# A change to a kernel

A Trainium2 kernel in raw Bass. Each change is traced through the code before it is run; then its result is given, and at the end why.

## The inputs

From the reference program:

~~~python
kernel_name = 'mk_audio_tower_d2_tok_audfeat256_r4_0c0dd4'
~~~

The reference program's inputs, by name, type and shape:

~~~text
x: float32 [64, 375, 16]
L0_tok_W: float32 [64, 256]
L0_tok_b: float32 [64]
L0_tok_gamma: float32 [64]
L0_tok_beta: float32 [64]
L0_attn_Wq: float32 [64, 64]
L0_attn_Wk: float32 [32, 64]
L0_attn_Wv: float32 [32, 64]
L0_attn_Wo: float32 [64, 64]
L0_ffn_gate_w: float32 [64, 8]
L0_ffn_gate_b: float32 [8]
L0_ffn_W1: float32 [8, 64, 128]
L0_ffn_b1: float32 [8, 128]
L0_ffn_W2: float32 [8, 128, 64]
L0_ffn_b2: float32 [8, 64]
L1_attn_x_mix: float32 [6, 64]
L1_attn_W_r: float32 [64, 64]
L1_attn_W_k: float32 [64, 64]
L1_attn_W_v: float32 [64, 64]
L1_attn_W_o: float32 [64, 64]
L1_attn_A_w: float32 [64, 64]
L1_attn_B_w: float32 [64, 64]
L1_attn_b_w: float32 [64]
L1_attn_A_a: float32 [64, 64]
L1_attn_B_a: float32 [64, 64]
L1_attn_b_a: float32 [64]
L1_attn_A_g: float32 [64, 128]
L1_attn_B_g: float32 [128, 64]
L1_attn_k_k: float32 [64]
L1_attn_k_a: float32 [64]
L1_attn_r_k: float32 [64]
L1_attn_gn_w: float32 [64]
L1_attn_gn_b: float32 [64]
L1_ffn_route_id: int32 [64]
L1_ffn_Wi: float32 [128, 64]
L1_ffn_bi: float32 [128]
L1_ffn_Wr: float32 [2, 16, 128, 128]
L1_ffn_br: float32 [2, 16, 128]
L1_ffn_Ws: float32 [2, 1, 128, 128]
L1_ffn_bs: float32 [2, 1, 128]
L1_ffn_Wo: float32 [64, 128]
L1_ffn_bo: float32 [64]
~~~

## The kernel

This version passes the check below. Parts that the changes do not touch are left out, as marked.

~~~python
import numpy as np
import concourse.bass as bass
from concourse import mybir
from contextlib import ExitStack
B, S_IN, F_IN = 64, 375, 16
PATCH, STRIDE, D = 16, 8, 64
T = (S_IN - PATCH) // STRIDE + 1
NH, NKV, HD = 8, 4, 8
E, HID = 8, 128
NR = 16
NL = 2
C = 4
PP = B // 2 // C
W = PP * T
LEVELS = (2, 4, 8, 16)
DECAY = -0.6065306597126334
SS_SCALE = 2.0 ** 20
NEG = -1.0e30
GROUPS = [
    [("tokA", 64), ("tokB", 64), ("mean", 128), ("vecs", 36)],
    [("wq", 128), ("wqr", 128), ("wk", 128), ("wkr", 128), ("wv", 2 * NKV * HD), ("cosq", T), ("sinq", T),
     ("cosk", T), ("sink", T), ("headmask", NH), ("identf", 128), ("wo", 128)],
# ... lines 23 to 28 left out
COL, GROUP_OF, N_CONST = {}, {}, 0
GROUP_RANGE = []
# ... lines 31 to 37 left out
VECS = ["tok_b", "gamma", "beta", "b_w", "b_a", "k_k", "k_a", "r_k", "gn_w", "gn_b", "bi", "bo",
        "eps_ln", "eps_gn", "zero", "ten_ln2", "mix0", "mix1", "mix2", "mix3", "mix4", "mix5", "eidx", "shared",
        "cw_mid", "cw_low", "rb_mid", "rb_low", "feat0", "feat1", "tok0", "tok1", "tok", "early0", "early1"]
H_, N_ = 0, W
def slot(i):
    return i * W
QBD_, KX_, VD_ = 5 * W, 8 * W, 16 * W
PB_ = VD_ + PP * 2 * NKV * 18
PT_ = PB_ + 512
XT_ = PT_ + 512
CH = T + 1
M4_, L_, TT_, U_, Y_ = slot(11), slot(9), slot(3), slot(19), slot(3)
KR_, X_, VT_, LT_, TB_, SA_ = ((slot(1), slot(17)), (slot(5), slot(7)), (slot(1), slot(17)), (slot(10), slot(15)),
                               (slot(5), slot(7)), (slot(5), slot(19)))
WG1_ = slot(19) + PP * D
ARENA = WG1_ + 2 * PP * 128
CW_ = slot(13) + 160
SEMS = """rb_steps r_steps g_steps cst0 cst1 cst2 cst3 cst4 cst_bf ids psum0 init oneka rb_split
# ... lines 56 to 58 left out
attT_mm attT wo_mm h1
gate_mm g_sub g_exp cw cwT_mm c_hi c_r c_mid cwT b2_mm b2_add
hid_mm gelu y_mm cwb y_mul acc
delta xi xa xi_late rk_mm rk vw_mm vw aw_mm aw_aa aw_sg ab_mm ab g_hid g_sig gg_mm gg cs ep em kk0 kk_sq kk_mm kk_cl kk_ln kk_rs
kk bt0 bt tk kp kt kr1 krr krb bon0 bon_mm bon vt_mm vt vd_hi
m_mm m_ev lv1 tt1 ltb ttb lt32 sab x_mm x_ev t_mm t_ev u_mm u_ev y_mm2 y_ev z_mm z_ev w_mm sa o_mm o_ev
gn_a bonb gn_g ro_mm h3 f_mm f_relu r_mm r_relu fo_mm fo out_done""".split()
LNS = ["lt", "l1", "l2", "l3", "gn", "l4"]
SEMS += [f"x{c}" for c in range(C)] + [f"wg{l}_{c}" for l in range(NL) for c in range(C)]
LAG = 2
def schedule():
    order = []
    def stage(*steps):
        for name, i in steps:
            order.extend((name, i, c) for c in range(C))
    def norm(k):
        stage(("mean", k), ("var", k))
    stage(("tok", 0))
    norm(0)
    norm(1)
    stage(("q", 0), ("k", 0), ("v", 0), ("s", 0), ("e", 0))
    units = [(i, c) for i in range(PP) for c in range(C)]
    for n in range(len(units) + LAG):
        if n < len(units):
            i, c = units[n]
            order.append(("t", i, c))
            if i < PP - 1:
                order.append(("s", i + 1, c))
        if n >= LAG:
            i, c = units[n - LAG]
            order.append(("pv", i, c))
        if 1 <= n <= len(units):
            i, c = units[n - 1]
            if i < PP - 1:
                order.append(("e", i + 1, c))
    stage(("attT", 0), ("wo", 0))
    norm(2)
    stage(("gate", 0))
    order.append(("top2", 0, 0))
    stage(("hid", 0), ("cwT", 0), ("cw2", 0), ("b2", 0), ("y", 0))
    for i in range(1, E):
        stage(("hid", i), ("y", i))
    norm(3)
    for c in range(C + 1):
        if c < C:
            order += [("mixes", 0, c), ("rk", 0, c)]
        if c:
            order.append(("vw", 0, c - 1))
    stage(("aw", 0), ("ab", 0), ("gh", 0), ("gg", 0), ("kk", 0), ("bon", 0), ("kb", 0), ("m", 0), ("m", 1),
          ("vt", 0))
    for i in range(len(LEVELS)):
        stage(("lx", i), ("lt", i))
    stage(("u", 0), ("y2", 0), ("z", 0), ("w", 0), ("o", 0))
    norm(4)
    stage(("ro", 0))
    norm(5)
    stage(("f", 0), ("r", 0), ("r", 1), ("fo", 0))
    return order
ORDER = schedule()
COUNT = {}
for _name, _i, _c in ORDER:
    COUNT[_name, _i, _c] = 1 + sum(1 for key in COUNT if key[0] == _name)
def audio_tower(nc, xT, consts, masks_bf, route, wr, out):
    fp32, bf16, i32 = mybir.dt.float32, mybir.dt.bfloat16, mybir.dt.int32
    ALU, ACT, AX = mybir.AluOpType, mybir.ActivationFunctionType, mybir.AxisListType
    ctx = ExitStack()
    with ctx:
        def sb(name, shape, dt):
            return ctx.enter_context(nc.sbuf_tensor(name, shape, dt))
        sem = {n: ctx.enter_context(nc.semaphore(n)) for n in SEMS}
        K = sb("K", [128, N_CONST], fp32)
        KB = sb("KB", [128, 128 + T + E * 128], bf16)
# ... lines 131 to 140 left out
        PS = ctx.enter_context(nc.psum_tensor("PS", [128, 2 * C, 512], fp32))
        def k(name, lo=0, hi=None, p0=0, p1=128):
            o, w = COL[name]
            return K[p0:p1, o + lo:o + (w if hi is None else hi)]
        def vec(name):
            o = COL["vecs"][0] + VECS.index(name)
            return K[:, o:o + 1]
        def a(c, off, n=W, p0=0, p1=128):
            return arena[p0:p1, c, off:off + n]
        def pair(ap, t=T):
            return ap.rearrange("q (p t) -> q p t", t=t)
        def bank(c, b, n=W, lo=0, p0=0, p1=128):
            return PS[p0:p1, 2 * c + b, lo:lo + n]
        def both(c, n=W):
            return PS[:, 2 * c:2 * c + 2, 0:n]
        def over_pairs(ap, n=PP):
            return ap.unsqueeze(1).broadcast_to([ap.shape[0], n, ap.shape[1]])
        def half(c, off, j, lo, n, rows=T):
            return arena[64 * j:64 * j + rows, c, off + lo:off + lo + n]
        def halves(ap):
            return ap.rearrange("q (b w) -> q b w", b=2)
        def to_bank(c, b, n, j, i, rows):
            return PS[64 * j:64 * j + rows, 2 * c + b, n * i:n * i + n]
        def m2(c):
            return a(c, M4_, 4 * W).rearrange("q (p u t) -> q p u t", u=4, t=T)[:, :, 2, :]
        def values_of(c, hh):
            vd = a(c, VD_, PP * 2 * NKV * 18, 64 * hh, 64 * hh + 64)
            to = vd.rearrange("q (p j g u) -> q p j g u", j=2, g=NKV, u=18)[:, :, :, :, 9 * hh:9 * hh + HD]
            ones = vd.rearrange("q (r u) -> q r u", u=18)[:, :, 9 * hh + HD]
            return to, ones, [bank(c, j, PP * NKV * HD, 0, 64 * hh, 64 * hh + 64).rearrange(
                "q (p g d) -> q p g d", g=NKV, d=HD) for j in range(2)]
        def gate(r, n=C * PP * E):
            return a(0, slot(14) + C * PP * E * r, n)
        def part_bf(c, i):
            return a(c, slot(i), W // 2).bitcast(bf16)
        rtmp = a(0, ARENA - 4 * B, 4 * B, 0, 1).rearrange("q (r b) -> q r b", b=B)
        identb, maskb, selb = KB[:, 0:128], KB[:, 128:128 + T], KB[:, 128 + T:]
        LN_EXP = "natural_log_exp_and_others"
        NORM_SLOTS = {p: (slot(2), slot(3)) for p in LNS}
        NORM_SLOTS["gn"] = (slot(10), slot(17))
        block = ctx.enter_context(nc.Block())
        @block.sync
        def _(sp):
            def load_consts(g):
                lo, hi = GROUP_RANGE[g]
                sp.dma_start(K[:, lo:hi], consts[:, lo:hi]).then_inc(sem[f"cst{g}"], 16)
# ... lines 187 to 189 left out
            sp.dma_start(rid[:], route[0:1, :]).then_inc(sem["ids"], 16)
            sp.dma_start(ridb[:], route[0:1, :].broadcast_to([3 * (NR + 1), B])).then_inc(sem["ids"], 16)
            load_consts(1)
            sp.dma_start(KB[:], masks_bf).then_inc(sem["cst_bf"], 16)
# ... lines 194 to 208 left out
            for c in range(C):
                sp.wait_ge(sem["fo"], c + 1)
                sp.dma_start(out[:, c * W:(c + 1) * W], a(c, slot(6))).then_inc(sem["out_done"], 16)
            sp.wait_ge(sem["out_done"], 16 * C)
        @block.gpsimd
        def _(pool):
# ... lines 215 to 219 left out
            def shared_plus_identity():
                pool.wait_ge(sem["cst4"], 16)
                pool.wait_ge(sem["cst1"], 16)
                for l in range(NL):
                    ws = k("Ws", 128 * l, 128 * l + 128)
                    g.tensor_tensor(ws, ws, k("identf"), ALU.add).then_inc(sem["wsI"], 1)
            def add_shared(l, c):
                pool.wait_ge(sem["wsI"], l + 1)
                pool.wait_ge(sem[f"wg{l}_{c}"], 16 * 2 * PP)
                w = WG0[:, 2 * PP * c:2 * PP * (c + 1), :] if l == 0 else a(c, WG1_, 2 * PP * 128).rearrange(
                    "q (b n) -> q b n", n=128)
                shared = k("Ws", 128 * l, 128 * l + 128).unsqueeze(1).broadcast_to([128, 2 * PP, 128])
                g.tensor_tensor(w, w, shared, ALU.add).then_inc(sem["wsum"], 1)
            for name, i, c in ORDER:
                n = COUNT[name, i, c]
                if name == "q":
                    pool.wait_ge(sem["q_mul"], n)
                    g.tensor_tensor(a(c, slot(2)), a(c, slot(2)), a(c, slot(3)), ALU.add).then_inc(sem["q_sum"], 1)
                elif name == "k":
                    pool.wait_ge(sem["k_mul"], n)
                    g.tensor_tensor(a(c, slot(4)), a(c, slot(4)), a(c, PT_), ALU.add).then_inc(sem["k_sum"], 1)
                elif name == "s":
                    pool.wait_ge(sem["k_sum"], COUNT["k", 0, c])
                    g.tensor_tensor(a(c, KX_ + i * W).rearrange("q (h t) -> q h t", t=T),
                                    a(c, slot(4) + i * T, T).unsqueeze(1).broadcast_to([128, NH, T]),
                                    k("headmask").unsqueeze(2).broadcast_to([128, NH, T]), ALU.mult).then_inc(sem["kx"], 1)
                    if (i, c) == (PP - 1, C - 1):
                        shared_plus_identity()
# ... lines 248 to 260 left out
                    pool.wait_ge(sem["kk"], n)
# ... lines 262 to 266 left out
                elif name == "m":
# ... lines 268 to 275 left out
                    tt2 = a(c, TT_ + 2 * p0 * T, W).rearrange("q (p t) -> q p t", t=2 * T)
                    g.tensor_tensor(tt2, tt2, over_pairs(k("eye2"), PP // 2), ALU.add).then_inc(sem["tt1"], 1)
                elif name == "lx" and i == 0:
                    add_shared(1, c)
# ... lines 280 to 283 left out
        def _(act):
            s = nc.scalar
            loaded = [None]
            def tables(name):
                if loaded[0] != name:
                    s.preload_act_table_set(name)
                    loaded[0] = name
            tables(LN_EXP)
            act.wait_ge(sem["cst0"], 16)
            for name, i, c in ORDER:
# ... lines 294 to 301 left out
                elif name == "var":
# ... lines 303 to 305 left out
                    s.activation(a(c, sq), bank(c, 1), ACT.Ln,
                                 bias=vec("eps_gn" if LNS[i] == "gn" else "eps_ln")).then_inc(sem["ln_log"], 1)
                    act.wait_ge(sem["ln_log"], n)
                    s.activation(a(c, sq), a(c, sq), ACT.Exp, scale=-0.5).then_inc(sem["ln_rs"], 1)
                elif name == "q":
                    if c == 0:
# ... lines 312 to 325 left out
                elif name == "e":
                    pb = a(c, PB_, 512).rearrange("q (h t) -> q h t", t=64)[:, :, 0:T]
                    tables(LN_EXP)
                    act.wait_ge(sem["s_sub"], COUNT["s", i, c])
                    s.activation(pb, pb, ACT.Exp).then_inc(sem["s_exp"], 1)
                elif name == "t":
                    act.wait_ge(sem["pt_mm"], n)
                    s.copy(a(c, PT_, 512).rearrange("q (r t) -> q r t", t=64)[:, :, 0:T],
                           bank(c, 1, 512).rearrange("q (r t) -> q r t", t=64)[:, :, 0:T]).then_inc(sem["pt_ev"], 1)
                elif name == "attT":
                    act.wait_ge(sem["attT_mm"], n)
                    s.copy(a(c, slot(4)), bank(c, 0)).then_inc(sem["attT"], 1)
                elif name == "top2":
                    tables(LN_EXP)
                    act.wait_ge(sem["g_sub"], n)
                    s.activation(gate(0), gate(0), ACT.Exp).then_inc(sem["g_exp"], 1)
                elif name == "cwT":
                    act.wait_ge(sem["cwT_mm"], n)
                    s.copy(part_bf(c, 10), bank(c, 1)).then_inc(sem["c_hi"], 1)
                elif name == "cw2":
                    act.wait_ge(sem["c_r"], n)
                    s.copy(part_bf(c, 11), a(c, slot(5))).then_inc(sem["c_mid"], 1)
                elif name == "hid":
                    tables("gelu_and_others")
                    act.wait_ge(sem["hid_mm"], n)
                    s.activation(halves(a(c, slot(6), 2 * W)), both(c), ACT.Gelu,
                                 bias=k("b1", i, i + 1)).then_inc(sem["gelu"], 1)
                elif name == "y":
                    act.wait_ge(sem["y_mm"], n)
# ... lines 355 to 360 left out
                elif name == "rk":
                    act.wait_ge(sem["rk_mm"], n)
                    s.copy(halves(a(c, slot(9), 2 * W)), both(c)).then_inc(sem["rk"], 1)
                elif name == "vw":
                    tables("sigmoid_and_others")
                    act.wait_ge(sem["vw_mm"], n)
                    s.copy(a(c, slot(11)), bank(c, 0))
                    s.activation(a(c, slot(12)), bank(c, 1), ACT.Tanh).then_inc(sem["vw"], 1)
                    act.wait_ge(sem["kk0"], n)
                    s.activation(a(c, slot(4)), a(c, slot(3)), ACT.Square).then_inc(sem["kk_sq"], 1)
# ... lines 371 to 374 left out
                elif name == "ab":
                    tables("sigmoid_and_others")
                    act.wait_ge(sem["ab_mm"], n)
                    s.activation(a(c, slot(15)), bank(c, 0), ACT.Sigmoid, bias=vec("b_a")).then_inc(sem["ab"], 1)
                elif name == "gh":
                    tables("sigmoid_and_others")
                    act.wait_ge(sem["g_hid"], n)
                    s.activation(halves(a(c, slot(16), 2 * W)), both(c), ACT.Sigmoid).then_inc(sem["g_sig"], 1)
                elif name == "gg":
                    act.wait_ge(sem["gg_mm"], n)
                    s.copy(a(c, slot(16)), bank(c, 0)).then_inc(sem["gg"], 1)
                elif name == "kk":
                    tables(LN_EXP)
                    act.wait_ge(sem["cs"], n)
                    s.activation(a(c, slot(13)), a(c, slot(12)), ACT.Exp, scale=DECAY).then_inc(sem["ep"], 1)
                    act.wait_ge(sem["kp"], n)
                    s.activation(a(c, slot(14)), a(c, slot(12)), ACT.Exp, scale=-DECAY).then_inc(sem["em"], 1)
                    act.wait_ge(sem["kk_cl"], n)
                    s.activation(a(c, slot(4)), a(c, slot(4)), ACT.Ln, scale=SS_SCALE).then_inc(sem["kk_ln"], 1)
# ... lines 394 to 408 left out
                elif name == "vt":
                    act.wait_ge(sem["vt_mm"], n)
                    for j in range(2):
                        last = s.activation(a(c, VT_[j], 512), bank(c, 0, 512), ACT.Copy, scale=vec(f"tok{j}"))
                    last.then_inc(sem["vt"], 1)
                    act.wait_ge(sem["bon"], n)
                    s.activation(a(c, slot(8)), a(c, slot(8)), ACT.Identity, bias=vec("gn_b")).then_inc(sem["bonb"], 1)
                elif name == "lt" and i == len(LEVELS) - 1:
# ... lines 417 to 448 left out
        def _(dve):
# ... lines 450 to 469 left out
            def split_biases():
                rows = 3 * (NR + 1)
                dve.wait_ge(sem["cst4"], 16)
                rb = k("Rb", 0, NL * 128, 0, rows)
                hi, out_ = rb_split[:, 0, :], rb_split[:, 1, :]
                v.tensor_copy(hi, rb).then_inc(sem["rb_steps"], 1)
                dve.wait_ge(sem["rb_steps"], 1)
                v.scalar_tensor_tensor(out=rb, in0=hi, scalar=vec("rb_mid")[0:rows, :], in1=rb, op0=ALU.mult,
                                       op1=ALU.add).then_inc(sem["rb_steps"], 1)
                dve.wait_ge(sem["rb_steps"], 2)
                v.tensor_copy(hi, rb).then_inc(sem["rb_steps"], 1)
                dve.wait_ge(sem["rb_steps"], 3)
                v.scalar_tensor_tensor(out=out_, in0=hi, scalar=vec("rb_low")[0:rows, :], in1=rb, op0=ALU.mult,
                                       op1=ALU.add).then_inc(sem["rb_split"], 1)
            route_ids()
            small = PP * E
            for name, i, c in ORDER:
# ... lines 487 to 492 left out
                elif name == "var":
# ... lines 494 to 497 left out
                    if LNS[i] == "lt":
                        dve.wait_ge(sem["ln_out"], n)
                        v.tensor_scalar(a(c, H_), a(c, dst), vec("gamma"), vec("beta"), ALU.mult,
                                        ALU.add).then_inc(sem["h0"], 1)
                    if LNS[i] == "gn":
                        dve.wait_ge(sem["ln_out"], n)
                        dve.wait_ge(sem["bonb"], c + 1)
                        v.scalar_tensor_tensor(out=a(c, dst), in0=a(c, dst), scalar=vec("gn_w"), in1=a(c, slot(8)),
                                               op0=ALU.mult, op1=ALU.add).then_inc(sem["gn_a"], 1)
                    if LNS[i] == "l3":
                        d, x = pair(a(c, slot(2))), pair(a(c, N_))
# ... lines 509 to 529 left out
                    v.tensor_copy(ones, vec("tok")[0:64, :].broadcast_to([64, PP * 2 * NKV]))
                    for j in range(2):
                        last = v.tensor_scalar(to[:, :, j], source[j], vec("tok")[0:64, :], None, ALU.mult)
# ... lines 533 to 541 left out
                elif name == "pv":
                    o = bank(c, 1, 512).rearrange("q (g u) -> q g u", g=NKV)[:, :, T:T + 18].rearrange(
                        "q g (h u) -> q g h u", u=HD + 1)
                    rec = orec[:, c, :].rearrange("q (g h) -> q g h", h=2).unsqueeze(3)
                    dve.wait_ge(sem["pv_mm"], n)
                    v.reciprocal(rec, o[:, :, :, HD:HD + 1]).then_inc(sem["o_rec"], 1)
                    dve.wait_ge(sem["o_rec"], n)
                    v.tensor_tensor(a(c, slot(2) + i * D, D).rearrange("q (g h d) -> q g h d", h=2, d=HD),
                                    o[:, :, :, 0:HD], rec.broadcast_to([128, NKV, 2, HD]), ALU.mult).then_inc(sem["att"], 1)
                    if (i, c) == (PP // 2, 0):
                        split_biases()
                elif name == "wo":
                    dve.wait_ge(sem["wo_mm"], n)
                    v.tensor_tensor(a(c, H_), a(c, H_), bank(c, 1), ALU.add).then_inc(sem["h1"], 1)
                elif name == "top2":
                    dve.wait_ge(sem["cst2"], 16)
                    dve.wait_ge(sem["gate_mm"], C)
                    steps = [0]
                    def step(instruction):
                        steps[0] += 1
                        instruction.then_inc(sem["g_steps"], 1)
                        dve.wait_ge(sem["g_steps"], steps[0])
                    def rows(r):
                        return gate(r).rearrange("q (r e) -> q r e", e=E)
                    def chunks(ap):
                        return ap.rearrange("q (c p e) -> q c p e", c=C, e=E)
                    def wide(ap):
                        return ap.unsqueeze(2).broadcast_to([128, C * PP, E])
                    prob, equal, first, rest = rows(0), rows(1), rows(2), rows(3)
                    top = gate(4, C * PP)
                    desc = k("desc").unsqueeze(1).broadcast_to([128, C * PP, E])
                    logits = PS.rearrange("q (c b) n -> q c b n", b=2)[:, :, 0, 0:small].rearrange(
                        "q c (p e) -> q c p e", e=E)
                    step(v.tensor_tensor(chunks(gate(0)), logits,
                                         k("gb").unsqueeze(1).unsqueeze(1).broadcast_to([128, C, PP, E]), ALU.add))
                    step(v.tensor_reduce(top, prob, AX.X, ALU.max))
                    v.tensor_tensor(prob, prob, wide(top), ALU.subtract).then_inc(sem["g_sub"], 1)
                    dve.wait_ge(sem["g_exp"], 1)
                    step(v.tensor_reduce(top, prob, AX.X, ALU.add))
                    step(v.reciprocal(top, top))
                    step(v.tensor_tensor(prob, prob, wide(top), ALU.mult))
                    for source, taken in ((prob, first), (rest, equal)):
                        step(v.tensor_reduce(top, source, AX.X, ALU.max))
                        step(v.tensor_tensor(equal, source, wide(top), ALU.is_equal))
                        step(v.tensor_tensor(equal, equal, desc, ALU.mult))
                        step(v.tensor_reduce(top, equal, AX.X, ALU.max))
                        step(v.tensor_tensor(taken, equal, wide(top), ALU.is_equal))
                        if taken is first:
                            step(v.scalar_tensor_tensor(out=rest, in0=first, scalar=-2.0, in1=prob, op0=ALU.mult,
                                                        op1=ALU.add))
                    step(v.tensor_tensor(equal, equal, first, ALU.add))
                    for cc in range(C):
                        def thrice(r):
                            return gate(r)[:, cc * small:(cc + 1) * small].rearrange(
                                "q (p e) -> q p e", e=E).unsqueeze(2).broadcast_to([128, PP, 3, E])
                        v.tensor_tensor(a(cc, CW_, 3 * small).rearrange("q (p r e) -> q p r e", r=3, e=E), thrice(1),
                                        thrice(0), ALU.mult).then_inc(sem["cw"], 1)
                elif name == "cwT":
                    dve.wait_ge(sem["c_hi"], n)
                    v.scalar_tensor_tensor(out=a(c, slot(5)), in0=part_bf(c, 10), scalar=vec("cw_mid"), in1=bank(c, 1),
                                           op0=ALU.mult, op1=ALU.add).then_inc(sem["c_r"], 1)
                elif name == "cw2":
                    dve.wait_ge(sem["c_mid"], n)
                    v.scalar_tensor_tensor(out=part_bf(c, 12), in0=part_bf(c, 11), scalar=vec("cw_low"),
                                           in1=a(c, slot(5)), op0=ALU.mult, op1=ALU.add).then_inc(sem["cwT"], 1)
                elif name == "b2":
                    dve.wait_ge(sem["b2_mm"], n)
                    v.tensor_tensor(a(c, H_), a(c, H_), bank(c, 0), ALU.add).then_inc(sem["b2_add"], 1)
                elif name == "y":
                    dve.wait_ge(sem["cwb"], n)
# ... lines 612 to 614 left out
                elif name == "rk":
                    if c == 0:
                        dve.wait_ge(sem["cst3"], 16)
                        dve.wait_ge(sem["oneka"], 1)
                    dve.wait_ge(sem["rk"], n)
                    v.tensor_scalar(a(c, slot(3)), a(c, slot(10)), vec("k_k"), None, ALU.mult).then_inc(sem["kk0"], 1)
                elif name == "aw":
# ... lines 622 to 624 left out
                    v.tensor_tensor_scan(a(c, slot(12)), k("reset"), a(c, slot(14)), 0.0, ALU.mult,
                                         ALU.add).then_inc(sem["cs"], 1)
                elif name == "gh":
                    dve.wait_ge(sem["ab"], n)
                    dve.wait_ge(sem["cs"], n)
                    v.tensor_scalar(a(c, slot(14)), a(c, slot(15)), vec("k_a"), oneka[:], ALU.mult,
                                    ALU.add).then_inc(sem["tk"], 1)
                    dve.wait_ge(sem["tk"], n)
                    v.tensor_tensor(a(c, slot(10)), a(c, slot(10)), a(c, slot(14)), ALU.mult).then_inc(sem["kp"], 1)
# ... lines 634 to 642 left out
                elif name == "kb":
                    dve.wait_ge(sem["em"], n)
                    v.tensor_tensor(a(c, slot(7)), a(c, slot(10)), a(c, slot(14)), ALU.mult).then_inc(sem["kt"], 1)
                    dve.wait_ge(sem["kk_rs"], n)
                    v.tensor_tensor(a(c, slot(3)), a(c, slot(3)), a(c, slot(4)), ALU.mult).then_inc(sem["kk"], 1)
                    dve.wait_ge(sem["kk"], n)
                    for j in range(2):
                        kr = a(c, KR_[j], 2 * W).rearrange("q (p u t) -> q p u t", u=2, t=T)
# ... lines 651 to 656 left out
                elif name == "bon":
                    dve.wait_ge(sem["bon_mm"], n)
                    v.scalar_tensor_tensor(out=a(c, slot(8)), in0=bank(c, 1), scalar=float(D), in1=a(c, slot(11)),
                                           op0=ALU.mult, op1=ALU.mult).then_inc(sem["bon"], 1)
                elif name == "m":
                    dve.wait_ge(sem["m_mm"], n)
# ... lines 663 to 677 left out
                                    level.unsqueeze(2).broadcast_to([128, 2, PP, T]), ALU.mult).then_inc(sem["x_ev"], 1)
# ... lines 679 to 697 left out
                                           op1=ALU.add).then_inc(sem["fo"], 1)
        @block.tensor
        def _(pe):
            def mm(o, l, r, start=True, stop=True):
                return nc.tensor.matmul(o, l, r, start=start, stop=stop)
            def m4(c, p, u):
                return a(c, M4_ + (4 * p + u) * T, T)
            def tt(c, p, u):
                return a(c, TT_ + (2 * p + u) * T, T)
# ... lines 707 to 709 left out
            for name, i, c in ORDER:
# ... lines 711 to 723 left out
                    mm(bank(c, 0), k("mean"), a(c, src)).then_inc(sem["ln_mean"], 1)
                elif name == "var":
                    pe.wait_ge(sem["ln_sq"], COUNT["mean", i, c])
                    mm(bank(c, 1), k("mean"), a(c, NORM_SLOTS[LNS[i]][1])).then_inc(sem["ln_var"], 1)
                elif name == "q":
                    if c == 0:
                        pe.wait_ge(sem["cst1"], 16)
                    pe.wait_ge(sem["ln_out"], COUNT["var", 1, c])
                    mm(bank(c, 0), k("wq"), a(c, N_))
                    mm(bank(c, 1), k("wqr"), a(c, N_)).then_inc(sem["q_mm"], 1)
# ... lines 734 to 757 left out
                elif name == "t":
                    pe.wait_ge(sem["s_exp"], COUNT["e", i, c])
                    if i:
                        pe.wait_ge(sem["att"], COUNT["pv", i - 1, c])
                    for g in range(NKV):
                        last = nc.tensor.transpose(bank(c, 1, 128, 128 * g), a(c, PB_ + 128 * g, 128), k("identf"))
# ... lines 764 to 772 left out
                elif name == "attT":
                    pe.wait_ge(sem["att"], COUNT["pv", PP - 1, c])
                    for p, j in pairs:
                        last = mm(bank(c, 0, T, p * T, 64 * j, 64 * j + 64), a(c, slot(2) + p * D, D),
                                  k("identf", 64 * j, 64 * j + T))
                    last.then_inc(sem["attT_mm"], 1)
                elif name == "wo":
                    pe.wait_ge(sem["attT"], n)
                    mm(bank(c, 1), k("wo"), a(c, slot(4))).then_inc(sem["wo_mm"], 1)
                elif name == "gate":
                    if c == 0:
                        pe.wait_ge(sem["cst2"], 16)
                    pe.wait_ge(sem["ln_out"], COUNT["var", 2, c])
                    for p, j in pairs:
                        last = mm(to_bank(c, 0, E, j, p, T), a(c, N_ + p * T, T), k("gw", j * E, j * E + E))
                    last.then_inc(sem["gate_mm"], 1)
                elif name == "cwT":
                    pe.wait_ge(sem["cw"], n)
                    pe.wait_ge(sem["gelu"], COUNT["hid", 0, c])
                    for p, j in pairs:
                        last = mm(to_bank(c, 1, T, j, p, 3 * E), a(c, CW_ + 3 * p * E, 3 * E), k("identf", 64 * j, 64 * j + T))
                    last.then_inc(sem["cwT_mm"], 1)
                elif name == "b2":
                    pe.wait_ge(sem["c_r"], n)
                    mm(bank(c, 0), k("b2"), a(c, slot(5))).then_inc(sem["b2_mm"], 1)
                elif name == "hid":
                    if i == 0:
                        pe.wait_ge(sem["g_steps"], 1)
                    else:
                        pe.wait_ge(sem["y_mul"], COUNT["y", i - 1, c])
                    for j in range(2):
                        last = mm(bank(c, j), k("w1", i * HID, i * HID + HID, 64 * j, 64 * j + 64), half(c, N_, j, 0, W, 64))
                    last.then_inc(sem["hid_mm"], 1)
                elif name == "y":
                    if i == 0:
                        pe.wait_ge(sem["cwT"], n)
                        pe.wait_ge(sem["b2_add"], n)
                    pe.wait_ge(sem["gelu"], n)
                    for j in range(2):
                        mm(bank(c, 0, W, 0, 64 * j, 64 * j + 64), k("w2", i * D, i * D + D), a(c, slot(6 + j)))
                    mm(bank(c, 1), selb[:, i * 128:i * 128 + 128], part_bf(c, 12)).then_inc(sem["y_mm"], 1)
                elif name == "rk":
                    if c == 0:
                        pe.wait_ge(sem["cst3"], 16)
                    pe.wait_ge(sem["xi"], 4 * n)
                    mm(bank(c, 0), k("Wr"), a(c, slot(3)))
                    mm(bank(c, 1), k("Wk"), a(c, slot(5))).then_inc(sem["rk_mm"], 1)
                elif name == "vw":
                    pe.wait_ge(sem["rk"], n)
                    mm(bank(c, 0), k("Wvf"), a(c, slot(6)))
                    mm(bank(c, 1), k("Aw"), a(c, slot(4))).then_inc(sem["vw_mm"], 1)
                elif name == "aw":
                    pe.wait_ge(sem["xi_late"], n)
                    pe.wait_ge(sem["vw"], n)
                    mm(bank(c, 0), k("Aa"), a(c, slot(7)))
                    mm(bank(c, 1), k("Bw"), a(c, slot(12))).then_inc(sem["aw_mm"], 1)
# ... lines 829 to 831 left out
                elif name == "gh":
                    pe.wait_ge(sem["ab"], n)
                    pe.wait_ge(sem["aw_sg"], n)
                    for j in range(2):
# ... lines 836 to 842 left out
                elif name == "kk":
                    pe.wait_ge(sem["kk_sq"], n)
                    mm(bank(c, 1), k("mean"), a(c, slot(4))).then_inc(sem["kk_mm"], 1)
                elif name == "bon":
                    pe.wait_ge(sem["bon0"], n)
                    pe.wait_ge(sem["kk_cl"], n)
                    mm(bank(c, 1), k("mean"), a(c, slot(8))).then_inc(sem["bon_mm"], 1)
                elif name == "m":
                    if i == 0:
                        for ready in ("bt", "kt", "krb", "kr1", "bon"):
                            pe.wait_ge(sem[ready], COUNT["kk", 0, c])
                    else:
                        pe.wait_ge(sem["m_ev"], COUNT["m", 0, c])
# ... lines 856 to 870 left out
                elif name == "lx":
                    if i == 0:
                        pe.wait_ge(sem["tt1"], COUNT["m", 1, c])
                        pe.wait_ge(sem["ltb"], COUNT["m", 1, c])
                        pe.wait_ge(sem["vt"], COUNT["vt", 0, c])
                    else:
                        pe.wait_ge(sem["t_ev"], COUNT["lt", i - 1, c])
                    for p, j in pairs:
                        last = mm(to_bank(c, 0, T, j, p, T), a(c, LT_[j] + p * T, T), tt(c, p, 0))
                    last.then_inc(sem["x_mm"], 1)
                elif name == "lt":
                    pe.wait_ge(sem["x_ev"], n)
                    for p in range(PP):
                        if i < len(LEVELS) - 1:
                            lo = (p % 4) * 2 * T
                            for j in range(2):
                                last = mm(PS[64 * j:64 * j + T, 2 * c + p // 4, lo:lo + T], tt(c, p, 1),
                                          a(c, X_[j] + p * T, T))
                            for j in range(2):
                                last = mm(PS[64 * j:64 * j + T, 2 * c + p // 4, lo + T:lo + 2 * T],
                                          a(c, X_[j] + p * T, T), tt(c, p, 1))
# ... lines 892 to 895 left out
                elif name == "u":
                    pe.wait_ge(sem["t_ev"], COUNT["lt", len(LEVELS) - 1, c])
                    for p, j in pairs:
                        last = mm(to_bank(c, 0, D, j, p, T), m4(c, p, 0), a(c, VT_[j] + p * D, D))
# ... lines 900 to 930 left out
                elif name == "f":
                    if c == 0:
                        pe.wait_ge(sem["cst4"], 16)
                        pe.wait_ge(sem["r_oh"], 1)
                        pe.wait_ge(sem["rb_split"], 1)
                    pe.wait_ge(sem["ln_out"], COUNT["var", 5, c])
                    for j in range(2):
                        last = mm(bank(c, j), k("Wi", 0, 128, 64 * j, 64 * j + 64), half(c, N_, j, 0, W, 64))
                    last.then_inc(sem["f_mm"], 1)
                elif name == "r":
                    if i == 0:
                        pe.wait_ge(sem["f_relu"], c + 1)
                    else:
                        pe.wait_ge(sem["r_relu"], COUNT["r", 0, c])
                    pe.wait_ge(sem["wsum"], n)
                    src = slot(2 if i == 0 else 4)
                    for j in range(2):
                        mm(pair(bank(c, j)), rb_split[:, 1, 128 * i:128 * i + 128],
                           oneh[:, 32 * j + PP * c:32 * j + PP * c + PP].unsqueeze(2).broadcast_to([3 * (NR + 1), PP, T]),
                           stop=False)
                    for j in range(2):
                        for p in range(PP):
                            b = PP * j + p
                            for lo in range(0, 128, 32):
# ... lines 955 to 963 left out
def shape_constants():
# ... lines 965 to 969 left out
    cos = np.tile(np.cos(emb).T, (2 * NH, 1)).astype(np.float32)
    sin = np.tile(np.sin(emb).T, (2 * NH, 1)).astype(np.float32)
    sign = np.tile(np.where(np.arange(HD) < HD // 2, -1.0, 1.0), 2 * NH)[:, None].astype(np.float32)
# ... lines 973 to 980 left out
    z["desc"] = np.tile(float(E) - np.arange(E)[None, :], (128, 1))
    z["reset"] = np.tile((np.arange(W) % T != 0)[None, :], (128, 1))
# ... lines 983 to 998 left out
def kernel(**inputs):
# ... lines 1000 to 1005 left out
    def bd(m):
        o = np.zeros((128, 2 * m.shape[1]), np.float32)
        o[:64, :m.shape[1]] = m
        o[64:, m.shape[1]:] = m
        return o
    def dup(m):
        return np.concatenate([m, m], 0)
# ... lines 1013 to 1016 left out
    cst.update(
        tokA=wt[:, :128].T, tokB=wt[:, 128:].T, wq=bd(wq.T), wqr=bd(wq[rot].T), wk=bd(wk.T), wkr=bd(wk[rot].T),
        wv=bd(inp["L0_attn_Wv"].T), wo=bd(inp["L0_attn_Wo"].T), gw=bd(inp["L0_ffn_gate_w"]),
        gb=np.tile(inp["L0_ffn_gate_b"][None], (128, 1)), b1=inp["L0_ffn_b1"].T,
# ... lines 1021 to 1027 left out
    b2 = np.zeros((128, 128), np.float32)
# ... lines 1029 to 1072 left out
    args = [nc.dram_tensor(n, v.shape, _mybir.dt.from_np(v.dtype), kind="ExternalInput").ap() for n, v in arrays.items()]
    args.append(nc.dram_tensor("out", (128, C * W), _mybir.dt.float32, kind="ExternalOutput").ap())
# ... lines 1075 to 1079 left out
~~~

## The check

Each version is built for the chip and then run in the instruction-level simulator with its race detector on. The run must end, and the outputs must be finite and agree with the reference within bounds. A version can fail by a data race, a semaphore race, a deadlock, NaN or inf, wrong values, a read of memory that it has not written, or a refusal by the build. The simulator fills memory that was never written with NaN and refuses most reads of bytes that still belong to an earlier tile. The race detector takes semaphore waits and drains, with what follows from them, as order. Queue order serves between TensorE's matmuls and transposes, except in the row-tile case below; on another engine it does not order a compute instruction's write after an earlier compute instruction's read, whatever the distance. It also counts as data races, when nothing orders them, two engines on one PSUM bank and 32-partition quadrant, reads included; two matmuls from different row tiles of one tiling mode into one bank and quadrant; and two Pool instructions in which different Q7 cores both read or both write the same 16 partitions, the cores being counted from each operand's start partition. A wait on an engine's compute instruction covers its earlier compute instructions. Most reads of SBUF or PSUM bytes last written under another tensor's name are refused, padding included.

## Change 1, to the kernel above

~~~diff
--- before.py
+++ after.py
@@ -66,54 +66,84 @@
 LNS = ["lt", "l1", "l2", "l3", "gn", "l4"]
 SEMS += [f"x{c}" for c in range(C)] + [f"wg{l}_{c}" for l in range(NL) for c in range(C)]
 LAG = 2
+TOP2_STEPS = 17
 def schedule():
-    order = []
-    def stage(*steps):
-        for name, i in steps:
-            order.extend((name, i, c) for c in range(C))
-    def norm(k):
-        stage(("mean", k), ("var", k))
-    stage(("tok", 0))
-    norm(0)
-    norm(1)
-    stage(("q", 0), ("k", 0), ("v", 0), ("s", 0), ("e", 0))
-    units = [(i, c) for i in range(PP) for c in range(C)]
-    for n in range(len(units) + LAG):
-        if n < len(units):
-            i, c = units[n]
-            order.append(("t", i, c))
-            if i < PP - 1:
-                order.append(("s", i + 1, c))
-        if n >= LAG:
-            i, c = units[n - LAG]
-            order.append(("pv", i, c))
-        if 1 <= n <= len(units):
-            i, c = units[n - 1]
-            if i < PP - 1:
-                order.append(("e", i + 1, c))
-    stage(("attT", 0), ("wo", 0))
-    norm(2)
-    stage(("gate", 0))
-    order.append(("top2", 0, 0))
-    stage(("hid", 0), ("cwT", 0), ("cw2", 0), ("b2", 0), ("y", 0))
-    for i in range(1, E):
-        stage(("hid", i), ("y", i))
-    norm(3)
-    for c in range(C + 1):
-        if c < C:
-            order += [("mixes", 0, c), ("rk", 0, c)]
-        if c:
-            order.append(("vw", 0, c - 1))
-    stage(("aw", 0), ("ab", 0), ("gh", 0), ("gg", 0), ("kk", 0), ("bon", 0), ("kb", 0), ("m", 0), ("m", 1),
-          ("vt", 0))
-    for i in range(len(LEVELS)):
-        stage(("lx", i), ("lt", i))
-    stage(("u", 0), ("y2", 0), ("z", 0), ("w", 0), ("o", 0))
-    norm(4)
-    stage(("ro", 0))
-    norm(5)
-    stage(("f", 0), ("r", 0), ("r", 1), ("fo", 0))
-    return order
+    halves_of_chunks = [range(0, C // 2), range(C // 2, C)]
+    def stage(cs, *steps):
+        return [(name, i, c) for name, i in steps for c in cs]
+    def norm(cs, k):
+        return stage(cs, ("mean", k), ("var", k))
+    def ahead(x, y):
+        out, taken = [], 0
+        for n, step in enumerate(x):
+            out.append(step)
+            while taken < len(y) and (taken + 1) * len(x) <= (n + 1) * len(y):
+                group = y[taken]
+                out += group if isinstance(group, list) else [group]
+                taken += 1
+        return out
+    def attention(cs):
+        out = []
+        units = [(i, c) for i in range(PP) for c in cs]
+        for n in range(len(units) + LAG):
+            if n < len(units):
+                i, c = units[n]
+                out.append(("t", i, c))
+                if i < PP - 1:
+                    out.append(("s", i + 1, c))
+            if n >= LAG:
+                i, c = units[n - LAG]
+                out.append(("pv", i, c))
+            if 1 <= n <= len(units):
+                i, c = units[n - 1]
+                if i < PP - 1:
+                    out.append(("e", i + 1, c))
+        return out
+    def after_attention(cs):
+        return (stage(cs, ("attT", 0), ("wo", 0)) + stage(cs, ("mean", 2)) + [stage(cs, ("var", 2))]
+                + stage(cs, ("gate", 0)) + [("top2", 0, cs[0])]
+                + [stage(cs, ("hid", 0))] + stage(cs, ("cwT", 0), ("cw2", 0), ("b2", 0)))
+    def experts(cs):
+        out = stage(cs, ("y", 0))
+        for i in range(1, E):
+            out += stage(cs, ("hid", i), ("y", i))
+        return out
+    def mix(cs):
+        out = stage(cs, ("mean", 3)) + [stage(cs, ("var", 3))]
+        for c in cs:
+            out += [("mixes", 0, c), ("rk", 0, c)]
+        return out + stage(cs, ("vw", 0))
+    def project(cs):
+        return stage(cs, ("aw", 0), ("ab", 0), ("gh", 0), ("gg", 0), ("kk", 0), ("bon", 0), ("kb", 0))
+    def invert(cs):
+        out = stage(cs, ("m", 0), ("m", 1), ("vt", 0))
+        for i in range(len(LEVELS)):
+            out += stage(cs, ("lx", i), ("lt", i))
+        return out
+    def solve(cs):
+        return stage(cs, ("u", 0), ("y2", 0), ("z", 0), ("w", 0), ("o", 0))
+    def finish(cs):
+        return norm(cs, 4) + stage(cs, ("ro", 0)) + norm(cs, 5) + stage(cs, ("f", 0))
+    def routed(cs):
+        return stage(cs, ("r", 0), ("r", 1), ("fo", 0))
+    a, b = halves_of_chunks
+    both_halves = range(C)
+    order = stage(both_halves, ("tok", 0)) + norm(both_halves, 0) + norm(both_halves, 1)
+    order += stage(both_halves, ("q", 0), ("k", 0), ("v", 0), ("s", 0), ("e", 0))
+    order += attention(a)
+    order += ahead(attention(b), after_attention(a))
+    order += ahead(experts(a), after_attention(b))
+    order += ahead(experts(b), mix(a))
+    order += ahead(mix(b), project(a))
+    order += ahead(invert(a), project(b))
+    order += ahead(invert(b), solve(a) + finish(a))
+    order += solve(b)
+    order += ahead(finish(b), routed(a))
+    order += routed(b)
+    flat = []
+    for step in order:
+        flat += step if isinstance(step, list) else [step]
+    return flat
 ORDER = schedule()
 COUNT = {}
 for _name, _i, _c in ORDER:
@@ -169,8 +199,8 @@
             ones = vd.rearrange("q (r u) -> q r u", u=18)[:, :, 9 * hh + HD]
             return to, ones, [bank(c, j, PP * NKV * HD, 0, 64 * hh, 64 * hh + 64).rearrange(
                 "q (p g d) -> q p g d", g=NKV, d=HD) for j in range(2)]
-        def gate(r, n=C * PP * E):
-            return a(0, slot(14) + C * PP * E * r, n)
+        def gate(c, r, n=C // 2 * PP * E):
+            return a(c, slot(14) + C // 2 * PP * E * r, n)
         def part_bf(c, i):
             return a(c, slot(i), W // 2).bitcast(bf16)
         rtmp = a(0, ARENA - 4 * B, 4 * B, 0, 1).rearrange("q (r b) -> q r b", b=B)
@@ -338,7 +368,7 @@
                 elif name == "top2":
                     tables(LN_EXP)
                     act.wait_ge(sem["g_sub"], n)
-                    s.activation(gate(0), gate(0), ACT.Exp).then_inc(sem["g_exp"], 1)
+                    s.activation(gate(c, 0), gate(c, 0), ACT.Exp).then_inc(sem["g_exp"], 1)
                 elif name == "cwT":
                     act.wait_ge(sem["cwT_mm"], n)
                     s.copy(part_bf(c, 10), bank(c, 1)).then_inc(sem["c_hi"], 1)
@@ -548,35 +578,36 @@
                     dve.wait_ge(sem["o_rec"], n)
                     v.tensor_tensor(a(c, slot(2) + i * D, D).rearrange("q (g h d) -> q g h d", h=2, d=HD),
                                     o[:, :, :, 0:HD], rec.broadcast_to([128, NKV, 2, HD]), ALU.mult).then_inc(sem["att"], 1)
-                    if (i, c) == (PP // 2, 0):
+                    if (i, c) == (2, 0):
                         split_biases()
                 elif name == "wo":
                     dve.wait_ge(sem["wo_mm"], n)
                     v.tensor_tensor(a(c, H_), a(c, H_), bank(c, 1), ALU.add).then_inc(sem["h1"], 1)
                 elif name == "top2":
                     dve.wait_ge(sem["cst2"], 16)
-                    dve.wait_ge(sem["gate_mm"], C)
-                    steps = [0]
+                    dve.wait_ge(sem["gate_mm"], c + C // 2)
+                    steps = [TOP2_STEPS * (n - 1)]
+                    rows_here = C // 2 * PP
                     def step(instruction):
                         steps[0] += 1
                         instruction.then_inc(sem["g_steps"], 1)
                         dve.wait_ge(sem["g_steps"], steps[0])
                     def rows(r):
-                        return gate(r).rearrange("q (r e) -> q r e", e=E)
+                        return gate(c, r).rearrange("q (r e) -> q r e", e=E)
                     def chunks(ap):
-                        return ap.rearrange("q (c p e) -> q c p e", c=C, e=E)
+                        return ap.rearrange("q (c p e) -> q c p e", c=C // 2, e=E)
                     def wide(ap):
-                        return ap.unsqueeze(2).broadcast_to([128, C * PP, E])
+                        return ap.unsqueeze(2).broadcast_to([128, rows_here, E])
                     prob, equal, first, rest = rows(0), rows(1), rows(2), rows(3)
-                    top = gate(4, C * PP)
-                    desc = k("desc").unsqueeze(1).broadcast_to([128, C * PP, E])
-                    logits = PS.rearrange("q (c b) n -> q c b n", b=2)[:, :, 0, 0:small].rearrange(
+                    top = gate(c, 4, rows_here)
+                    desc = k("desc").unsqueeze(1).broadcast_to([128, rows_here, E])
+                    logits = PS.rearrange("q (c b) n -> q c b n", b=2)[:, c:c + C // 2, 0, 0:small].rearrange(
                         "q c (p e) -> q c p e", e=E)
-                    step(v.tensor_tensor(chunks(gate(0)), logits,
-                                         k("gb").unsqueeze(1).unsqueeze(1).broadcast_to([128, C, PP, E]), ALU.add))
+                    step(v.tensor_tensor(chunks(gate(c, 0)), logits,
+                                         k("gb").unsqueeze(1).unsqueeze(1).broadcast_to([128, C // 2, PP, E]), ALU.add))
                     step(v.tensor_reduce(top, prob, AX.X, ALU.max))
                     v.tensor_tensor(prob, prob, wide(top), ALU.subtract).then_inc(sem["g_sub"], 1)
-                    dve.wait_ge(sem["g_exp"], 1)
+                    dve.wait_ge(sem["g_exp"], n)
                     step(v.tensor_reduce(top, prob, AX.X, ALU.add))
                     step(v.reciprocal(top, top))
                     step(v.tensor_tensor(prob, prob, wide(top), ALU.mult))
@@ -590,11 +621,11 @@
                             step(v.scalar_tensor_tensor(out=rest, in0=first, scalar=-2.0, in1=prob, op0=ALU.mult,
                                                         op1=ALU.add))
                     step(v.tensor_tensor(equal, equal, first, ALU.add))
-                    for cc in range(C):
+                    for cc in range(C // 2):
                         def thrice(r):
-                            return gate(r)[:, cc * small:(cc + 1) * small].rearrange(
+                            return gate(c, r)[:, cc * small:(cc + 1) * small].rearrange(
                                 "q (p e) -> q p e", e=E).unsqueeze(2).broadcast_to([128, PP, 3, E])
-                        v.tensor_tensor(a(cc, CW_, 3 * small).rearrange("q (p r e) -> q p r e", r=3, e=E), thrice(1),
+                        v.tensor_tensor(a(c + cc, CW_, 3 * small).rearrange("q (p r e) -> q p r e", r=3, e=E), thrice(1),
                                         thrice(0), ALU.mult).then_inc(sem["cw"], 1)
                 elif name == "cwT":
                     dve.wait_ge(sem["c_hi"], n)
@@ -797,7 +828,7 @@
                     mm(bank(c, 0), k("b2"), a(c, slot(5))).then_inc(sem["b2_mm"], 1)
                 elif name == "hid":
                     if i == 0:
-                        pe.wait_ge(sem["g_steps"], 1)
+                        pe.wait_ge(sem["g_steps"], TOP2_STEPS * (c // (C // 2)) + 1)
                     else:
                         pe.wait_ge(sem["y_mul"], COUNT["y", i - 1, c])
                     for j in range(2):
~~~

### Trace

**Step 1. Hunks in order.**
- `TOP2_STEPS = 17` and a new `schedule()`: chunks split into halves a = {0,1} and b = {2,3}, merged by `ahead`. This alters the order on every engine that walks `ORDER`, every `COUNT`, and so every wait written with `n`.
- `gate(c, r)`: 128 columns per row set, in chunk c instead of chunk 0, at `slot(14)`.
- ACT `top2`: `gate(c, 0)`; `g_sub` and `g_exp` now count to 2.
- DVE `pv`: `split_biases()` at (2, 0) instead of (4, 0).
- DVE `top2`: runs per half; waits `gate_mm` at c + 2, `g_steps` from 17·(n−1), `g_exp` at n; logits from two chunks; `cw` for c + cc.
- PE `hid`: `g_steps` wait becomes 17·(c // 2) + 1.

**Step 2. Is 17 the number of `step` calls?** The logits add and the max make 2; the `g_sub` instruction is not a step. Sum, reciprocal and multiply make 5. The first loop trip has 5 plus the `rest` step, the second has 5: 16. The final add makes 17. The half b call starts at 17 and its first increment gives 18. `hid` for c = 2 waits for 17·1 + 1 = 18, which the DVE reaches only after reading half b's logits. Consistent.

**Step 3. `gate` space.** T = 45, W = 360, PP = 8. Each row set is 2·8·8 = 128 columns; `top` starts at 512 and has 16, so the span is slot(14)..slot(14)+528, ending inside slot 15. `CW_` covers slot(13)+160..+352, below slot(14). KX (slots 8 to 15) held those bytes during attention, but that half's `top2` waits `gate_mm`, and PE issues the gate matmuls behind its last `s` matmuls. No overlap found. The logits slice `[:, c:c + C // 2, 0, 0:small]` has shape 128, 2, 64, matching `chunks`. `gate_mm` ≥ 2 and ≥ 4 match two increments per half.

**Step 4. Norm counts.** Does `mean` order still equal `var` order? Norms run as 0 and 1 for all chunks, then 2a, 2b, 3a, 3b, 4a, 5a, 4b, 5b; no merge interleaves two norms. The two names are listed in the same order, so `ln_sq` and `ln_out` waits agree. `bonb` at c + 1 and `f_relu` at c + 1 also hold, since chunks 0, 1 precede 2, 3.

**Step 5. Counts shared by two names.** The hazard is a wait with one step name's `n` on a semaphore incremented under another name. PE `y` has exactly this: `pe.wait_ge(sem["gelu"], n)`, where n = COUNT["y", i, c], while ACT increments `gelu` under `hid`. In the old order hid(i, c) and y(i, c) had equal counts. In the new one, hid(0, b) sits in `after_attention(b)`, merged into `experts(a)`, but y(0, b) comes only in `experts(b)`. Where does hid(0, b) land?

`experts(a)` has 2 + 7·4 = 30 steps. `after_attention(b)` has 17 items: attT 2, wo 2, mean 2, var group 1, gate 2, top2 1, hid group 1, cwT 2, cw2 2, b2 2. The hid group has index 10, so it is taken when 11·30 ≤ (n+1)·17, that is 330/17 = 19.4, after step 20.

The steps of `experts(a)` are: y(0) at 1–2; expert 1 at 3–6; 2 at 7–10; 3 at 11–14; 4 at 15–18; hid(5) at 19–20, y(5) at 21–22; hid(6) at 23–24, y(6) at 25–26; hid(7) at 27–28, y(7) at 29–30.

**Step 6. `gelu` values by hand.**
- First: hid(0,0), hid(0,1) are 1, 2, and y(0,0), y(0,1) wait for 1, 2. Correct.
- Middle: hid(5,0), hid(5,1) are 11, 12; then hid(0,2), hid(0,3) are 13, 14. y(5,0), y(5,1) wait for 11, 12. Correct.
- hid(6,0), hid(6,1) are 15, 16, but y(6,0), y(6,1) have n = 13, 14. The gelus of chunks 2 and 3 meet those waits.
- Last of half a: hid(7,0), hid(7,1) are 17, 18; y(7,0), y(7,1) wait for 15, 16.

In half b, hid(1,2) is 19 and y(1,2) has n = 19, so the counts agree again, and y(0,2) waits for 17, merely later than needed.

**Step 7. Does anything else order y(6,0) after gelu(6,0)?** The accesses: ACT reads `both(c)`, banks 0 and 1 of chunk 0, and writes `halves(a(c, slot(6), 2 * W))`. PE y(6,0) reads `a(c, slot(6 + j))` and writes `bank(c, 0)` and `bank(c, 1)`. PE waits from hid(6,0) onward:
- hid(6,0) and hid(6,1) wait `y_mul` of y(5). That product depends on `cwb` of y(5), which ACT can reach without gelu(6,0).
- cwT items have indices 11 and 12: 12·30/17 = 21.2 and 13·30/17 = 22.9, after steps 22 and 23. They wait `cw` and `gelu` 13 and 14.
- b2 items come after steps 29 and 30, since 16·30/17 = 28.2. Their `c_r` waits are too late.
- For i = 6 the `cwT` and `b2_add` waits in `y` are skipped.

So no wait reaches `gelu` 15. The PE queue has y(6,0) directly behind hid(6,1), while ACT is itself held on `hid_mm` ≥ 15. The PSUM page of the Trainium skill says the hardware does not arbitrate such a bank clash: a TensorE write beside a ScalarE read in one bank and quadrant is an error. The SBUF read of slot 6 against ACT's write is a second unordered pair.

**Step 8. Remaining counts.** `r` waits `wsum` ≥ n with the order r0a, r1a, r0b, r1b; r(1,0) now has n = 3. Whether that covers `add_shared(1, 0)` depends on where `add_shared(0, c)` is called, in left-out lines, so nothing is concluded. `split_biases` moves to pv(2, 0) and waits `cst4`; the DMA's own lines are left out too. `vw` waits `rk` n, with both names in order 0, 1, 2, 3. ACT `hid` waits `hid_mm` with the same name's n, so that pair holds.

**Step 9. Weighing.** Steps 5 to 7 rest wholly on printed lines: the `y` wait is two short for experts 6 and 7 of half a, and no other wait stands in. It is met on every schedule as a pair without order, at y(6,0). Values could also go wrong, since stale expert-5 gelus may be read, but the race detector reports the pair itself. A hang through the `cst4` wait is only possible. The forecast is a data race on chunk 0's PSUM banks and slot 6.

Verdict before the run: it fails with a data race (chance of passing: 4 in 100).

### Result

The version deadlocked.

~~~text
DeadlockException: Deadlock detected!
simulate(): machine quiescent with 39 timeline(s) still parked — deadlock:
  core 0 I-2109: parked on SemWait { wait: SyncWait { sync_type: semaphore, id: 166, ant_name: Some("y_mul"), wait_mode: sem_ge_imm, wait_value: Some(1), wait_reg: None }, receive_overhead_ns: 35 }
  core 0 I-2400: parked on SemWait { wait: SyncWait { sync_type: semaphore, id: 142, ant_name: Some("pt_mm"), wait_mode: sem_ge_imm, wait_value: Some(3), wait_reg: None }, receive_overhead_ns: 8 }
[cut]
~~~

## Trying a fix

The printed part of the message, which is cut, has I-2400 parked on `pt_mm` at 3; `y_mul` at 1 lies downstream. With two chunks, `attention` emits `t`(1,0) at n = 2 and, later in that same trip, `pv`(0,0). PE `t`(1,0) waits for `att` at COUNT["pv", 0, 0] = 1, so PE waits for a step behind itself in its queue and ACT's third `t` never gets `pt_mm` 3. With four chunks `pv`(0,0) came two trips earlier. The lag must be below the chunks per half, so 1.

PE `y` holds a second block: `y`(0,2) has n = 17, yet `cwT` and `b2_add` end at 4. Its `gelu` wait is the slip of steps 5 to 7. All three need the producer's count, which leaves the split schedule intact.

~~~diff
--- before.py
+++ after.py
@@ -66,5 +66,5 @@
 LNS = ["lt", "l1", "l2", "l3", "gn", "l4"]
 SEMS += [f"x{c}" for c in range(C)] + [f"wg{l}_{c}" for l in range(NL) for c in range(C)]
-LAG = 2
+LAG = 1
 TOP2_STEPS = 17
 def schedule():
@@ -837,7 +837,7 @@
                 elif name == "y":
                     if i == 0:
-                        pe.wait_ge(sem["cwT"], n)
-                        pe.wait_ge(sem["b2_add"], n)
-                    pe.wait_ge(sem["gelu"], n)
+                        pe.wait_ge(sem["cwT"], COUNT["cw2", 0, c])
+                        pe.wait_ge(sem["b2_add"], COUNT["b2", 0, c])
+                    pe.wait_ge(sem["gelu"], COUNT["hid", i, c])
                     for j in range(2):
                         mm(bank(c, 0, W, 0, 64 * j, 64 * j + 64), k("w2", i * D, i * D + D), a(c, slot(6 + j)))
~~~

With lag 1, `pv`(0,0) is emitted at n = 1, ahead of `t`(1,0) at n = 2, and every later pair likewise. The `y` waits become reachable and exact: 3 and 4 for half b, 15 for `y`(6,0). `r`(1,0) is covered because PE already waited for `tt1` of half b, which Pool raises after `add_shared(1, 0)`. The remaining risk is a left-out wait with a count from the old order, such as one on `acc`, so passing is likely but not sure. Chance of passing: 66 in 100.

The patched version passed the check.

The run confirms that both the lag and the `y` waits no longer block; neither hunk was tested alone, and the patched version was not run on a chip. The patch cures the fault and keeps the split, giving up one unit of lag. "must be below the chunks per half" holds only for the printed trip order: with `pv` emitted before `t`, lag 2 would also clear this wait by the printed lines (not run). That `y_mul` "lies downstream" guesses at left-out lines.

## Why change 1 failed

The deciding rule comes from the code: an engine's stream cannot pass a wait whose increment depends, directly or through another engine, on a later instruction of the same stream. That `pv_mm` stands behind PE's `t` rests on left-out lines. Four chunks protected the kernel, since a lag of 2 was less than the chunk count. A chip would hang too (not run).

For `y`, a count above all the increments that a semaphore ever gets is never reached, and a count that is reached before this chunk's own increment does not order the wait after that increment. Equal places of `hid` and `y` in the old order, and `y` at i = 0 coming before all other `y`, kept those counts right.

The trace in hindsight. No step ran `attention(cs)`. Step 1 put it inside one line on the new `schedule()`, and Step 5 began its search at the shared counts. The lag was assumed to survive the halving. Listing the first three units and reading `if i: pe.wait_ge(sem["att"], ...)` would have shown the cycle.

Step 1 overstates when it says that every `COUNT` changes: those of `tok`, `q`, `k` and `v`, for example, stay as they were.

Step 9 is false three times: Steps 5 to 7 do not rest "wholly on printed lines", since the instructions that raise `cwb` and `y_mul` are left out, the race is not "met on every schedule", because the run stops in the first half's attention, and the forecast of a data race is wrong, since the run deadlocked.

The arithmetic of Steps 5 to 7 recounts correctly. It points to a real second fault by the code, which the failing run never reached and no run showed alone; the patched version waits for `COUNT["hid", i, c]`.

Step 6 is right that the `gelu` wait of y(0,2) is "merely later than needed", but Step 8, on the remaining counts, missed that the `cwT` and `b2_add` waits of that same `y` could never be met. No run reached that further deadlock; the patched version waits for the counts of `cw2` and `b2`.

To carry over. When a software-pipelined schedule is split over fewer chunks, list its first units again and check that each step waiting on the previous round of the same chunk still comes after that round's producer in the same engine's order.
